# A change to a kernel

A Trainium2 kernel in Tile. Each change is traced through the code before it is run; then its result is given, and at the end why.

## The inputs

From the reference program:

~~~python
kernel_name = 'mk_adj_resnorm_d2_adj_512_871908'
def setup_inputs(seed: int = 0):
    np.random.seed(seed)
    _w = jnp.asarray
    def _rec_inputs():
        import jax
        import jax.numpy as jnp
        _gk = jax.random.key(seed)
        x = -0.001547 + 1.001 * jax.random.normal(jax.random.fold_in(_gk, 1), (128, 128, 512), jnp.float32)
        _a = jax.random.bernoulli(jax.random.fold_in(_gk, 2), 0.0625, (128, 128))
        _a = jnp.logical_or(_a, jnp.swapaxes(_a, -1, -2))
        _a = jnp.logical_or(_a, jnp.eye(128, dtype=bool))
        _af = _a.astype(jnp.float32)
        _af = _af * jax.random.uniform(jax.random.fold_in(_gk, 3), (128, 128), jnp.float32, 0.05, 0.237401)
        adj = _af
        return x, adj
    x, adj = _rec_inputs()
    def _L0_gnn_setup():
        import jax, jax.numpy as jnp
        import numpy as np
        key = jax.random.key(seed)
        k1, k2, k3, k4 = jax.random.split(key, 4)
        B, D, N = (4, 128, 512)
        scale = 1.0 / np.sqrt(2 * D)
        x = jax.random.normal(k1, (B, D, N), dtype=jnp.float32)
        W1 = jax.random.normal(k2, (D, D), dtype=jnp.float32) * scale
        W2 = jax.random.normal(k3, (D, D), dtype=jnp.float32) * scale
        b = jax.random.normal(k4, (D,), dtype=jnp.float32) * scale
        return {'x': x, 'W1': W1, 'W2': W2, 'b': b}
    _L0_gnn_all = _L0_gnn_setup()
    _L0_gnn_in = {k: v for k, v in _L0_gnn_all.items() if k in ('b', )}
    del _L0_gnn_all
    def _L1_gnn_setup():
        import jax, jax.numpy as jnp
        import numpy as np
        B, N, D, H = (16, 1025, 512, 8)
        LN_EPS = 1e-05
        def _make_mask(key, n):
            n_proto = n - 1
            adj = jax.random.bernoulli(key, 0.03, (n_proto, n_proto)).astype(jnp.float32)
            adj = jnp.clip(adj + adj.T + jnp.eye(n_proto, dtype=jnp.float32), 0.0, 1.0)
            mask = jnp.zeros((n, n), dtype=jnp.float32)
            mask = mask.at[0, :].set(1.0).at[:, 0].set(1.0)
            mask = mask.at[1:, 1:].set(adj)
            return mask
        key = jax.random.key(seed)
        ks = jax.random.split(key, 7)
        s = 1.0 / np.sqrt(D)
        return {'x': jax.random.normal(ks[0], (B, N, D), dtype=jnp.float32), 'w_qkv': jax.random.uniform(ks[1], (D, 3 * D), dtype=jnp.float32, minval=-s, maxval=s), 'w_proj': jax.random.uniform(ks[2], (D, D), dtype=jnp.float32, minval=-s, maxval=s), 'b_proj': jnp.zeros((D,), dtype=jnp.float32), 'ln_gamma': jnp.ones((D,), dtype=jnp.float32), 'ln_beta': jnp.zeros((D,), dtype=jnp.float32), 'attn_mask': _make_mask(ks[3], N)}
    _L1_gnn_all = _L1_gnn_setup()
    _L1_gnn_in = {k: v for k, v in _L1_gnn_all.items() if k in ('w_qkv', 'w_proj', 'b_proj', 'ln_gamma', 'ln_beta', )}
    del _L1_gnn_all
    return {
        "x": x,
        "adj": adj,
        "L0_gnn_b": _L0_gnn_in["b"],
        "L1_gnn_w_qkv": _L1_gnn_in["w_qkv"],
        "L1_gnn_w_proj": _L1_gnn_in["w_proj"],
        "L1_gnn_b_proj": _L1_gnn_in["b_proj"],
        "L1_gnn_ln_gamma": _L1_gnn_in["ln_gamma"],
        "L1_gnn_ln_beta": _L1_gnn_in["ln_beta"],
    }
~~~

## The kernel

This version passes the check below.

~~~python
from contextlib import ExitStack
import concourse.bass as bass
import concourse.tile as tile
from concourse import mybir
from concourse.masks import make_identity
from concourse._compat import with_exitstack
FP = mybir.dt.float32
FR = mybir.dt.float32r
I32 = mybir.dt.int32
AF = mybir.ActivationFunctionType
ALU = mybir.AluOpType
AX = mybir.AxisListType
H = 8
EPS = 1e-5
MASKED = -1e30
HIGH = -4096
HALF = 4096.0
@with_exitstack
def tile_adj_resnorm_d2(
    ctx: ExitStack,
    tc: tile.TileContext,
    x: bass.AP,
    adj: bass.AP,
    b0: bass.AP,
    w_qkv: bass.AP,
    w_proj: bass.AP,
    b_proj: bass.AP,
    ln_gamma: bass.AP,
    ln_beta: bass.AP,
    out: bass.AP,
):
    nc = tc.nc
    B, T, D = x.shape
    P = 128
    assert T == P and D == 512 and B % 4 == 0
    G = 4
    NG = B // G
    KC = D // P
    HD = D // H
    HP = H // 2
    scale = HD ** -0.5
    const = ctx.enter_context(tc.tile_pool(name="const", bufs=1))
    xpool = ctx.enter_context(tc.tile_pool(name="xpool", bufs=7))
    group = ctx.enter_context(tc.tile_pool(name="group", bufs=1))
    work = ctx.enter_context(tc.tile_pool(name="work", bufs=2))
    small = ctx.enter_context(tc.tile_pool(name="small", bufs=4))
    dram = ctx.enter_context(tc.tile_pool(name="dram", bufs=16, space=bass.MemoryType.DRAM))
    ps_1 = ctx.enter_context(tc.tile_pool(name="ps_1", bufs=4, space=bass.MemoryType.PSUM))
    ps_2 = ctx.enter_context(tc.tile_pool(name="ps_2", bufs=2, space=bass.MemoryType.PSUM))
    xs, x1s, rms, pa, mv0s, pts, hs, forms = {}, {}, {}, {}, {}, {}, {}, {}
    pps, qkTs, vs, pscs, es, ppts, eTs = {}, {}, {}, {}, {}, {}, {}
    pavs, oTs, xbs, pos, os, mv1s, norms = {}, {}, {}, {}, {}, {}, {}
    def load_x(b):
        xt = xpool.tile([P, D], FP, tag="xt", name=f"xt_{b}")
        nc.sync.dma_start(xt, x[b])
        xs[b] = xt
    adj_sb = const.tile([P, P], FP, name="adj_sb")
    nc.scalar.dma_start(adj_sb, adj)
    b0_sb = const.tile([P, 1], FP, name="b0_sb")
    nc.scalar.dma_start(b0_sb, b0.rearrange("(p o) -> p o", o=1))
    ident = const.tile([P, P], FP, name="ident")
    make_identity(nc, ident)
    adjT_ps = ps_1.tile([P, P], FP, tag="ps1", name="adjT_ps")
    nc.tensor.transpose(adjT_ps, adj_sb, ident)
    adjT = const.tile([P, P], FP, name="adjT")
    nc.vector.tensor_copy(adjT, adjT_ps)
    mask = const.tile([P, P], FP, name="mask")
    nc.vector.tensor_scalar(mask, adj_sb, 0.0, MASKED, op0=ALU.is_equal, op1=ALU.mult)
    mask_b = mask[:, None, :].to_broadcast([P, H, P])
    w_h = const.tile([P, KC, 3 * D], FR, name="w_h")
    w_l = const.tile([P, KC, 3 * D], FR, name="w_l")
    w_d = const.tile([P, KC, 3 * D], FR, name="w_d")
    raws = {}
    def part(c):
        if c < KC:
            return w_qkv[c * P : (c + 1) * P, 2 * D :], lambda w: w[:, c, 2 * D :]
        n, k = divmod(c - KC, 2)
        cs = slice(k * D + n * P, k * D + (n + 1) * P)
        return w_qkv[:, cs].rearrange("(c p) f -> p c f", p=P), lambda w: w[:, :, cs]
    def load_w(c):
        raws[c] = work.tile([P, D], FP, tag="o", bufs=5, name=f"wraw_{c}")
        src, _ = part(c)
        nc.sync.dma_start(raws[c] if c < KC else raws[c].rearrange("p (c f) -> p c f", c=KC), src)
    def split_w(c):
        dst = part(c)[1]
        shape = (lambda t: t) if c < KC else lambda t: t.rearrange("p (c f) -> p c f", c=KC)
        raw = raws.pop(c)
        wh = work.tile([P, D], FP, tag="xh", name=f"wh_{c}")
        nc.vector.tensor_scalar(wh.bitcast(I32), raw.bitcast(I32), HIGH, None, op0=ALU.bitwise_and)
        nc.scalar.copy(dst(w_h), shape(wh))
        nc.vector.tensor_tensor(raw, raw, wh, op=ALU.subtract)
        nc.scalar.activation(dst(w_l), shape(raw), AF.Copy, scale=HALF)
        nc.vector.scalar_tensor_tensor(
            dst(w_d), shape(wh), -1.0 / HALF, shape(raw), op0=ALU.mult, op1=ALU.add,
        )
    wproj_sb = const.tile([P, KC, D], FP, name="wproj_sb")
    def row(vec):
        return bass.AP(tensor=vec.tensor, offset=vec.offset, ap=[[0, P], [1, D]])
    bproj_sb = const.tile([P, D], FP, name="bproj_sb")
    gamma_sb = const.tile([P, D], FP, name="gamma_sb")
    mhalf = const.tile([P, G], FP, name="mhalf")
    nc.vector.memset(mhalf, -0.5)
    nc.scalar.activation(mhalf, mhalf, AF.Copy)
    def load_rest():
        nc.sync.dma_start(wproj_sb, w_proj.rearrange("(c p) f -> p c f", p=P))
        nc.sync.dma_start(bproj_sb, row(b_proj))
        nc.sync.dma_start(gamma_sb, row(ln_gamma))
    def norm_of(mv, n, name):
        ve = small.tile([P, n], FP, tag=f"ve{n}", name=f"ve_{name}")
        nc.gpsimd.tensor_scalar(ve, mv[:, :, 1], EPS, None, op0=ALU.add)
        r = small.tile([P, n], FP, tag=f"rstd{n}", name=f"rstd_{name}")
        nc.gpsimd.tensor_tensor(r, ve, mhalf[:, :n], op=ALU.pow)
        return r
    def shift_of(mv, r, n, name):
        nm = small.tile([P, n], FP, tag=f"nm{n}", name=f"nm_{name}")
        nc.gpsimd.tensor_scalar(nm, mv[:, :, 0], -1.0, None, op0=ALU.mult)
        nc.gpsimd.tensor_tensor(nm, nm, r, op=ALU.mult)
        return nm
    def stats(mv, src, name):
        st = small.tile([P, 6], FP, tag="bnst", name=f"st_{name}")
        nc.vector.bn_stats(st, src)
        nc.vector.bn_aggr(mv, st)
    def conv(b):
        g, i = divmod(b, G)
        if i == 0:
            rms[g] = small.tile([P, G], FP, tag="rm", name=f"rm_{g}")
        pa[b] = ps_1.tile([P, D], FP, tag="ps1", name=f"pa_{b}")
        nc.tensor.matmul(pa[b], adjT, xs[b], start=True, stop=True)
    def conv_max(b):
        g, i = divmod(b, G)
        nc.vector.tensor_reduce(rms[g][:, i : i + 1], pa.pop(b), AX.X, ALU.max)
    def relu_0(b, n):
        g, i = divmod(b, G)
        r = rms[g][:, i : i + n]
        nc.gpsimd.tensor_scalar(r, r, b0_sb, 0.0, op0=ALU.add, op1=ALU.max)
        if i == 0:
            mv0s[g] = small.tile([P, G, 2], FP, tag="mv0", name=f"mv0_{g}")
    def add_0(b):
        g, i = divmod(b, G)
        nc.scalar.activation(xs[b], xs[b], AF.Identity, bias=rms[g][:, i : i + 1])
    def stats_0(b):
        g, i = divmod(b, G)
        stats(mv0s[g][:, i, :], xs[b], f"0_{b}")
    def rstd_0(b, n):
        g, i = divmod(b, G)
        mv = mv0s[g][:, i : i + n, :]
        rstd = norm_of(mv, n, f"0_{b}")
        nm = shift_of(mv, rstd, n, f"0_{b}")
        for k in range(n):
            norms[b + k, 0] = rstd[:, k : k + 1], nm[:, k : k + 1]
    def norm_0(b):
        rstd, nm = norms.pop((b, 0))
        nc.scalar.activation(xs[b], xs[b], AF.Identity, bias=nm, scale=rstd)
    def keep_0(b):
        x1s[b] = dram.tile([P, D], FP, tag="x1", name=f"x1_{b}")
        nc.sync.dma_start(x1s[b], xs[b])
    def transpose_x(b):
        g, i = divmod(b, G)
        pts[b] = ps_1.tile([P, KC, P], FP, tag="ps1", name=f"ptx_{b}")
        xt = xs[b]
        for c in range(KC):
            nc.tensor.transpose(pts[b][:, c, :], xt[:, c * P : (c + 1) * P], ident)
    def split_x(b):
        g, i = divmod(b, G)
        if i == 0:
            forms[g] = [
                group.tile([P, KC, G, P], FR, tag=f"x{n}", name=f"x{n}_{g}") for n in "hld"
            ]
        fh, fl, fd = (f[:, :, i, :] for f in forms[g])
        pt = pts.pop(b)
        xh = work.tile([P, KC, P], FP, tag="xh", name=f"xh_{b}")
        nc.vector.tensor_scalar(xh.bitcast(I32), pt.bitcast(I32), HIGH, None, op0=ALU.bitwise_and)
        hs[b] = fh, xh
        nc.vector.tensor_tensor(fl, pt, xh, op=ALU.subtract)
        nc.vector.scalar_tensor_tensor(
            fd, fl.bitcast(FP), -HALF, xh, op0=ALU.mult, op1=ALU.add,
        )
    def split_high(b):
        nc.scalar.copy(*hs.pop(b))
    def product(key, two, terms):
        if two:
            pp = ps_2.tile([P, 2, D], FP, tag="ps2", name=f"pp_{key}")
            pm, pd = pp[:, 0, :], pp[:, 1, :]
        else:
            pm = ps_1.tile([P, D], FP, tag="ps1", name=f"pm_{key}")
            pd = ps_1.tile([P, D], FP, tag="ps1", name=f"pd_{key}")
        for kc in range(KC):
            h, l, _ = terms(kc)
            nc.tensor.matmul(pm, *h, start=(kc == 0), stop=False)
            nc.tensor.matmul(pm, *l, start=False, stop=(kc == KC - 1))
        for kc in range(KC):
            nc.tensor.matmul(pd, *terms(kc)[2], start=(kc == 0), stop=(kc == KC - 1))
        pps[key] = pm, pd
    def dense(g, j):
        parts = [*zip(forms[g], (w_h, w_l, w_d))]
        if j < G:
            product((g, j), j % 2 == 0, lambda kc: [(f[:, kc, j, :], w[:, kc, 2 * D :]) for f, w in parts])
            return
        c, k = divmod(j - G, 2)
        cs = slice(k * D + c * P, k * D + (c + 1) * P)
        product(
            (g, j), j % 2 == 0,
            lambda kc: [(w[:, kc, cs], f[:, kc].rearrange("p g t -> p (g t)")) for f, w in parts],
        )
    def dense_to(g, j):
        if g not in vs:
            vs[g] = group.tile([P, G, D], FP, tag="v", bufs=2, name=f"v_{g}")
            qkTs[g] = group.tile([P, 2 * KC, G, P], FP, tag="qkT", name=f"qkT_{g}")
        if j < G:
            return vs[g][:, j, :]
        c, k = divmod(j - G, 2)
        return qkTs[g][:, k * KC + c].rearrange("p g t -> p (g t)")
    def dense_main(g, j):
        nc.scalar.activation(dense_to(g, j), pps[g, j][0], AF.Copy, scale=1.0 + 1.0 / HALF)
    def dense_rest(g, j):
        dst = dense_to(g, j)
        nc.vector.tensor_tensor(dst, dst, pps.pop((g, j))[1], op=ALU.add)
    def scores(b):
        g, i = divmod(b, G)
        qkT = qkTs[g]
        pscs[b] = psc = ps_2.tile([P, 2, HP, P], FP, tag="ps2", name=f"psc_{b}")
        for hp in range(HP):
            for s in range(2):
                hs = slice(s * HD, (s + 1) * HD)
                nc.tensor.matmul(
                    psc[:, s, hp, :], qkT[hs, hp, i, :], qkT[hs, KC + hp, i, :],
                    start=True, stop=True,
                )
    def masked(b):
        e = work.tile([P, H, P], FP, tag="e", bufs=4, name=f"e_{b}")
        nc.vector.scalar_tensor_tensor(
            e, pscs.pop(b).rearrange("p s a m -> p (s a) m"), scale, mask_b,
            op0=ALU.mult, op1=ALU.add,
        )
        es[b] = e
    def row_max(b):
        nmax = small.tile([P, H], FP, tag="nmax", name=f"nmax_{b}")
        nc.vector.tensor_reduce(nmax, es[b], AX.X, ALU.max, negate=True)
        es[b] = es[b], nmax
    def exps(b):
        e, nmax = es[b]
        sums = small.tile([P, H], FP, tag="sums", name=f"sums_{b}")
        for j in range(H):
            nc.scalar.activation(
                e[:, j, :], e[:, j, :], AF.Exp, bias=nmax[:, j : j + 1],
                accum_out=sums[:, j : j + 1],
            )
        es[b] = e, sums
    def weights(b):
        e, sums = es[b]
        nc.vector.reciprocal(sums, sums)
        nc.vector.tensor_tensor(e, e, sums[:, :, None].to_broadcast([P, H, P]), op=ALU.mult)
    def transpose_e(b):
        e, _ = es.pop(b)
        ppts[b] = ps_2.tile([P, H, P], FP, tag="ps2", name=f"ppt_{b}")
        for j in range(H):
            nc.tensor.transpose(ppts[b][:, j, :], e[:, j, :], ident)
    def weights_T(b):
        eTs[b] = work.tile([P, H, P], FP, tag="eT", bufs=1, name=f"eT_{b}")
        nc.scalar.copy(eTs[b], ppts.pop(b))
    def attend(b):
        g, i = divmod(b, G)
        eT = eTs.pop(b)
        pavs[b] = ps_1.tile([P, HP, P], FP, tag="ps1", name=f"pav_{b}")
        for hp in range(HP):
            for s in range(2):
                h = 2 * hp + s
                nc.tensor.matmul(
                    pavs[b][s * HD : (s + 1) * HD, hp, :], vs[g][:, i, h * HD : (h + 1) * HD],
                    eT[:, s * HP + hp, :], start=True, stop=True,
                )
    def heads(b):
        oTs[b] = work.tile([P, HP, P], FP, tag="oT", name=f"oT_{b}")
        nc.scalar.copy(oTs[b], pavs.pop(b))
    def residual(b):
        xbs[b] = work.tile([P, D], FP, tag="xb", bufs=4, name=f"xb_{b}")
        nc.sync.dma_start(xbs[b], x1s.pop(b))
    def residual_beta(b):
        nc.gpsimd.dma_start(xbs[b], row(ln_beta), accum_op=ALU.add)
    def project(b):
        oT = oTs.pop(b)
        pos[b] = ps_1.tile([P, D], FP, tag="ps1", name=f"po_{b}")
        for c in range(KC):
            nc.tensor.matmul(
                pos[b], oT[:, c, :], wproj_sb[:, c, :], start=(c == 0), stop=(c == KC - 1),
            )
    def projected(b):
        os[b] = work.tile([P, D], FP, tag="o", bufs=5, name=f"o_{b}")
        nc.vector.tensor_tensor(os[b], pos.pop(b), bproj_sb, op=ALU.add)
        if b < B - G:
            nc.gpsimd.dma_start(xbs[b], os[b], accum_op=ALU.add)
    def stats_1(b):
        mv1s[b] = small.tile([P, 1, 2], FP, tag="mv1", name=f"mv1_{b}")
        stats(mv1s[b][:, 0, :], os[b], f"1_{b}")
        norms[b, 1] = norm_of(mv1s[b], 1, f"1_{b}")
    def norm_1(b):
        o = os[b]
        if b >= B - G:
            nc.vector.tensor_tensor(xbs[b], xbs[b], o, op=ALU.add)
        nc.vector.scalar_tensor_tensor(
            o, o, mv1s.pop(b)[:, 0, 0:1], gamma_sb, op0=ALU.subtract, op1=ALU.mult,
        )
        nc.vector.scalar_tensor_tensor(
            o, o, norms.pop((b, 1)), xbs.pop(b), op0=ALU.mult, op1=ALU.add,
        )
    def stats_2(b):
        mv = small.tile([P, 1, 2], FP, tag="mv2", name=f"mv2_{b}")
        stats(mv[:, 0, :], os[b], f"2_{b}")
        rstd = norm_of(mv, 1, f"2_{b}")
        norms[b, 2] = rstd, shift_of(mv, rstd, 1, f"2_{b}")
    def norm_2(b):
        o = os.pop(b)
        rstd, nm = norms.pop((b, 2))
        nc.scalar.activation(o, o, AF.Identity, bias=nm, scale=rstd)
        nc.sync.dma_start(out[b], o)
    plan = []
    def at(place, f, *a):
        plan.append((place, len(plan), f, a))
    CHUNK, DENSE, STEP = 2.8, 33.9, 7.85
    PERIOD = DENSE + G * STEP
    def normed(b, u, v, w, z):
        at(u, stats_1, b)
        at(v, norm_1, b)
        at(w, stats_2, b)
        at(z, norm_2, b)
    def attention(g, t, step):
        for i in range(G):
            u = t + step * i
            now, last, nxt, far = (
                (lambda place, f, *a, k=k: at(u + place, f, (g + k) * G + i, *a))
                if 0 <= g + k < NG else (lambda *a: None)
                for k in (0, -1, 1, 2)
            )
            back = 4.45 - step if i else 0.0
            last(back, transpose_e)
            last(back + 1.1, weights_T)
            now(1.4 if i else 2.3, scores)
            now(2.6 if i else 3.4, masked)
            now(3.5, row_max)
            now(6.3, exps)
            if g >= 0:
                nxt(2.5 if i else 1.0, transpose_x)
                nxt(3.0 if i else 1.5, split_x)
                nxt(4.6, split_high)
            if g >= 0:
                far(-20.0, load_x)
                far((1.3, 2.9, 2.9, 4.9)[i], conv)
                far((2.2, 3.8, 3.8, 5.8)[i], conv_max)
            last(3.5, attend)
            last(4.4, heads)
            last(5.4, project)
            last(8.8, projected)
            last(-12.0, residual)
            last(-8.0, residual_beta)
            if NG - 1 <= g:
                v = u + 8.9 if g == NG else u + 12.5 + 2.0 * i
                normed((g - 1) * G + i, v, v + 1.5, v + 3.1, v + (8.6 if g == NG else 5.6))
                now(10.0, weights)
    def dense_steps(g, js, t):
        for n, j in enumerate(js):
            u = t + CHUNK * n
            at(u, dense, g, j)
            at(u + 1.9, dense_main, g, j)
            at(u + CHUNK, dense_rest, g, j)
    def beside_dense(g, t):
        if g + 1 < NG:
            b = (g + 1) * G
            u = t if g else t + 19.5
            at(u - 1.0, relu_0, b, G)
            for i in range(G):
                at(u + 0.6 + 1.3 * i, add_0, b + i)
                at(u + 1.3 + 1.3 * i, stats_0, b + i)
            at(u + 6.5, rstd_0, b, G)
            for i in range(G):
                at(u + 9.0 + 1.0 * i, norm_0, b + i)
                at(u + 10.0 + 1.0 * i, keep_0, b + i)
        for i in range(G):
            if g > 0:
                at(t + 6.0 + 3.0 * i, weights, (g - 1) * G + i)
            if g > 1:
                u = t + (10.0 + 5.0 * i if g < NG - 1 else (4.0, 9.0, 14.0, 27.6)[i])
                normed((g - 2) * G + i, u, u + 2.0, u + 3.5, u + 6.0)
    for b in range(G):
        at(-20, load_x, b)
        u = -15 + 1.75 * b
        at(u, conv, b)
        at(u + 1.8, conv_max, b)
        at(u + 2.5, relu_0, b, 1)
        at(u + 2.9, add_0, b)
        at(u + 3.6, stats_0, b)
        at(u + 4.5, rstd_0, b, 1)
        at(u + 6.0, norm_0, b)
        at(u + 7.0, keep_0, b)
        at(u + 7.0, transpose_x, b)
        at(u + 8.2 + 0.7 * b, split_x, b)
        at(u + 8.9 + 0.7 * b, split_high, b)
        if b < 3:
            at(-16, load_x, G + b)
        else:
            at(2, load_x, G + b)
        at(11.1, conv, G + b)
        at(12 + b, conv_max, G + b)
    places = [-10.5, -8.9, -7.2, -4.9] + [5 + 3.0 * n for n in range(2 * KC)]
    for c, place in enumerate(places):
        at(places[c - 5] + 0.1 if c >= 5 else -19, load_w, c)
        at(place, split_w, c)
    at(places[-1], load_rest)
    for g in range(NG):
        t = PERIOD * g
        beside_dense(g, t)
        if g < NG - 1:
            dense_steps(g, range(3 * KC), t)
            attention(g, t + DENSE, STEP)
        else:
            dense_steps(g, range(G, 3 * KC), t)
            t += 2 * KC * CHUNK + 0.4
            attention(g, t, 6.6)
            t += G * 6.6
            dense_steps(g, range(G), t)
            attention(NG, t + G * CHUNK + 0.4, 5.6)
    def run(steps, engines):
        with tc.manual_schedule(engines=engines):
            for _, _, f, a in steps:
                f(*a)
    plan.sort(key=lambda p: p[:2])
    run([p for p in plan if p[0] < 0], None)
    run([p for p in plan if p[0] >= 0], {mybir.EngineType.PE, mybir.EngineType.Activation})
_INS = [
    "x", "adj", "L0_gnn_b", "L1_gnn_w_qkv", "L1_gnn_w_proj", "L1_gnn_b_proj",
    "L1_gnn_ln_gamma", "L1_gnn_ln_beta",
]
def kernel(**inputs):
    import numpy as _np
    import concourse.bacc as _bacc
    import concourse.tile as _tile
    from concourse.bass_utils import run_bass_kernel_spmd as _run
    nc = _bacc.Bacc("TRN2", target_bir_lowering=False, num_devices=1)
    arrays, args = {}, []
    for name in _INS:
        a = _np.ascontiguousarray(inputs[name])
        arrays[f"in_{name}_dram"] = a
        args.append(nc.dram_tensor(f"in_{name}_dram", a.shape, mybir.dt.from_np(a.dtype), kind="ExternalInput").ap())
    args.append(nc.dram_tensor("out_dram", inputs["x"].shape, FP, kind="ExternalOutput").ap())
    with _tile.TileContext(nc) as tc:
        tile_adj_resnorm_d2(tc, *args)
    r = _run(nc, [arrays], core_ids=[0])
    return r.results[0]["out_dram"]
~~~

## The check

Each version is built for the chip and then run in the instruction-level simulator with its race detector on. The run must end, and the outputs must be finite and agree with the reference within bounds. A version can fail by a data race, a semaphore race, a deadlock, NaN or inf, wrong values, a read of memory that it has not written, or a refusal by the build. The simulator fills memory that was never written with NaN and refuses most reads of bytes that still belong to an earlier tile. Tile gives a tile its slot at its first write; tiles of one tag take their slots in the order in which the code first writes them, while other ready work may be reordered; a deadlock over slots is found when the kernel is built.

## Change 1, to the kernel above

~~~diff
--- before.py
+++ after.py
@@ -40,21 +40,21 @@
     HP = H // 2
     scale = HD ** -0.5
     const = ctx.enter_context(tc.tile_pool(name="const", bufs=1))
-    xpool = ctx.enter_context(tc.tile_pool(name="xpool", bufs=7))
+    xpool = ctx.enter_context(tc.tile_pool(name="xpool", bufs=6))
     group = ctx.enter_context(tc.tile_pool(name="group", bufs=1))
     work = ctx.enter_context(tc.tile_pool(name="work", bufs=2))
     small = ctx.enter_context(tc.tile_pool(name="small", bufs=4))
     dram = ctx.enter_context(tc.tile_pool(name="dram", bufs=16, space=bass.MemoryType.DRAM))
     ps_1 = ctx.enter_context(tc.tile_pool(name="ps_1", bufs=4, space=bass.MemoryType.PSUM))
     ps_2 = ctx.enter_context(tc.tile_pool(name="ps_2", bufs=2, space=bass.MemoryType.PSUM))
-    xs, x1s, rms, pa, mv0s, pts, hs, forms = {}, {}, {}, {}, {}, {}, {}, {}
+    xs, x1s, rms, pa, mv0s, pts, hs = {}, {}, {}, {}, {}, {}, {}
     pps, qkTs, vs, pscs, es, ppts, eTs = {}, {}, {}, {}, {}, {}, {}
-    pavs, oTs, xbs, pos, os, mv1s, norms = {}, {}, {}, {}, {}, {}, {}
+    pavs, oTs, xbs, os, mv1s, norms = {}, {}, {}, {}, {}, {}
     def load_x(b):
         xt = xpool.tile([P, D], FP, tag="xt", name=f"xt_{b}")
         nc.sync.dma_start(xt, x[b])
         xs[b] = xt
-    adj_sb = const.tile([P, P], FP, name="adj_sb")
+    adj_sb = work.tile([P, D], FP, tag="xh", name="adj_sb")[:, :P]
     nc.scalar.dma_start(adj_sb, adj)
     b0_sb = const.tile([P, 1], FP, name="b0_sb")
     nc.scalar.dma_start(b0_sb, b0.rearrange("(p o) -> p o", o=1))
@@ -70,40 +70,47 @@
     w_h = const.tile([P, KC, 3 * D], FR, name="w_h")
     w_l = const.tile([P, KC, 3 * D], FR, name="w_l")
     w_d = const.tile([P, KC, 3 * D], FR, name="w_d")
+    p_h = const.tile([P, KC, D], FR, name="p_h")
+    p_l = const.tile([P, KC, D], FR, name="p_l")
+    p_d = const.tile([P, KC, D], FR, name="p_d")
+    qkv_forms, proj_forms = (w_h, w_l, w_d), (p_h, p_l, p_d)
     raws = {}
     def part(c):
         if c < KC:
-            return w_qkv[c * P : (c + 1) * P, 2 * D :], lambda w: w[:, c, 2 * D :]
+            return w_qkv[c * P : (c + 1) * P, 2 * D :], [w[:, c, 2 * D :] for w in qkv_forms]
+        if c >= 3 * KC:
+            c -= 3 * KC
+            return w_proj[c * P : (c + 1) * P, :], [w[:, c, :] for w in proj_forms]
         n, k = divmod(c - KC, 2)
         cs = slice(k * D + n * P, k * D + (n + 1) * P)
-        return w_qkv[:, cs].rearrange("(c p) f -> p c f", p=P), lambda w: w[:, :, cs]
+        return w_qkv[:, cs].rearrange("(c p) f -> p c f", p=P), [w[:, :, cs] for w in qkv_forms]
+    def shaped(c, t):
+        return t.rearrange("p (c f) -> p c f", c=KC) if KC <= c < 3 * KC else t
     def load_w(c):
-        raws[c] = work.tile([P, D], FP, tag="o", bufs=5, name=f"wraw_{c}")
-        src, _ = part(c)
-        nc.sync.dma_start(raws[c] if c < KC else raws[c].rearrange("p (c f) -> p c f", c=KC), src)
+        if c < 3 * KC:
+            raws[c] = work.tile([P, H * P], FP, tag="e", bufs=4, name=f"wraw_{c}")[:, :D]
+        else:
+            raws[c] = work.tile([P, D], FP, tag="o", bufs=4, name=f"wraw_{c}")
+        nc.sync.dma_start(shaped(c, raws[c]), part(c)[0])
     def split_w(c):
-        dst = part(c)[1]
-        shape = (lambda t: t) if c < KC else lambda t: t.rearrange("p (c f) -> p c f", c=KC)
+        _, (dst_h, dst_l, dst_d) = part(c)
         raw = raws.pop(c)
         wh = work.tile([P, D], FP, tag="xh", name=f"wh_{c}")
         nc.vector.tensor_scalar(wh.bitcast(I32), raw.bitcast(I32), HIGH, None, op0=ALU.bitwise_and)
-        nc.scalar.copy(dst(w_h), shape(wh))
+        nc.scalar.copy(dst_h, shaped(c, wh))
         nc.vector.tensor_tensor(raw, raw, wh, op=ALU.subtract)
-        nc.scalar.activation(dst(w_l), shape(raw), AF.Copy, scale=HALF)
+        nc.scalar.activation(dst_l, shaped(c, raw), AF.Copy, scale=HALF)
         nc.vector.scalar_tensor_tensor(
-            dst(w_d), shape(wh), -1.0 / HALF, shape(raw), op0=ALU.mult, op1=ALU.add,
-        )
-    wproj_sb = const.tile([P, KC, D], FP, name="wproj_sb")
+            dst_d, shaped(c, wh), -1.0 / HALF, shaped(c, raw), op0=ALU.mult, op1=ALU.add,
+        )
     def row(vec):
         return bass.AP(tensor=vec.tensor, offset=vec.offset, ap=[[0, P], [1, D]])
-    bproj_sb = const.tile([P, D], FP, name="bproj_sb")
     gamma_sb = const.tile([P, D], FP, name="gamma_sb")
     mhalf = const.tile([P, G], FP, name="mhalf")
     nc.vector.memset(mhalf, -0.5)
+    square = const.tile([P, D], mybir.dt.bfloat16, name="square")
     nc.scalar.activation(mhalf, mhalf, AF.Copy)
-    def load_rest():
-        nc.sync.dma_start(wproj_sb, w_proj.rearrange("(c p) f -> p c f", p=P))
-        nc.sync.dma_start(bproj_sb, row(b_proj))
+    def load_gamma():
         nc.sync.dma_start(gamma_sb, row(ln_gamma))
     def norm_of(mv, n, name):
         ve = small.tile([P, n], FP, tag=f"ve{n}", name=f"ve_{name}")
@@ -123,7 +130,7 @@
     def conv(b):
         g, i = divmod(b, G)
         if i == 0:
-            rms[g] = small.tile([P, G], FP, tag="rm", name=f"rm_{g}")
+            rms[g] = small.tile([P, G], FP, tag="rm", bufs=2, name=f"rm_{g}")
         pa[b] = ps_1.tile([P, D], FP, tag="ps1", name=f"pa_{b}")
         nc.tensor.matmul(pa[b], adjT, xs[b], start=True, stop=True)
     def conv_max(b):
@@ -133,21 +140,31 @@
         g, i = divmod(b, G)
         r = rms[g][:, i : i + n]
         nc.gpsimd.tensor_scalar(r, r, b0_sb, 0.0, op0=ALU.add, op1=ALU.max)
+    def add_0(b):
+        g, i = divmod(b, G)
         if i == 0:
-            mv0s[g] = small.tile([P, G, 2], FP, tag="mv0", name=f"mv0_{g}")
-    def add_0(b):
-        g, i = divmod(b, G)
-        nc.scalar.activation(xs[b], xs[b], AF.Identity, bias=rms[g][:, i : i + 1])
+            mv0s[g] = [small.tile([P, G], FP, tag=f"{n}0", bufs=2, name=f"{n}0_{g}") for n in ("sum", "ssq")]
+        nc.scalar.activation(
+            xs[b], xs[b], AF.Identity, bias=rms[g][:, i : i + 1], accum_out=mv0s[g][0][:, i : i + 1],
+        )
+    def mean_0(b, n):
+        g, i = divmod(b, G)
+        m = mv0s[g][0][:, i : i + n]
+        nc.gpsimd.tensor_scalar(m, m, -1.0 / D, None, op0=ALU.mult)
     def stats_0(b):
         g, i = divmod(b, G)
-        stats(mv0s[g][:, i, :], xs[b], f"0_{b}")
+        nc.scalar.activation(
+            square, xs[b], AF.Square, bias=mv0s[g][0][:, i : i + 1],
+            accum_out=mv0s[g][1][:, i : i + 1],
+        )
     def rstd_0(b, n):
         g, i = divmod(b, G)
-        mv = mv0s[g][:, i : i + n, :]
-        rstd = norm_of(mv, n, f"0_{b}")
-        nm = shift_of(mv, rstd, n, f"0_{b}")
+        nmean, ssq = (m[:, i : i + n] for m in mv0s[g])
+        nc.gpsimd.tensor_scalar(ssq, ssq, 1.0 / D, EPS, op0=ALU.mult, op1=ALU.add)
+        nc.gpsimd.tensor_tensor(ssq, ssq, mhalf[:, :n], op=ALU.pow)
+        nc.gpsimd.tensor_tensor(nmean, nmean, ssq, op=ALU.mult)
         for k in range(n):
-            norms[b + k, 0] = rstd[:, k : k + 1], nm[:, k : k + 1]
+            norms[b + k, 0] = ssq[:, k : k + 1], nmean[:, k : k + 1]
     def norm_0(b):
         rstd, nm = norms.pop((b, 0))
         nc.scalar.activation(xs[b], xs[b], AF.Identity, bias=nm, scale=rstd)
@@ -160,23 +177,20 @@
         xt = xs[b]
         for c in range(KC):
             nc.tensor.transpose(pts[b][:, c, :], xt[:, c * P : (c + 1) * P], ident)
-    def split_x(b):
-        g, i = divmod(b, G)
-        if i == 0:
-            forms[g] = [
-                group.tile([P, KC, G, P], FR, tag=f"x{n}", name=f"x{n}_{g}") for n in "hld"
-            ]
-        fh, fl, fd = (f[:, :, i, :] for f in forms[g])
-        pt = pts.pop(b)
-        xh = work.tile([P, KC, P], FP, tag="xh", name=f"xh_{b}")
-        nc.vector.tensor_scalar(xh.bitcast(I32), pt.bitcast(I32), HIGH, None, op0=ALU.bitwise_and)
-        hs[b] = fh, xh
-        nc.vector.tensor_tensor(fl, pt, xh, op=ALU.subtract)
+    x_forms = [group.tile([P, KC, G, P], FR, name=f"x_{n}") for n in "hld"]
+    def split(key, src, dsts):
+        fh, fl, fd = dsts
+        xh = work.tile([P, KC, P], FP, tag="xh", name=f"xh_{key}")
+        nc.vector.tensor_scalar(xh.bitcast(I32), src.bitcast(I32), HIGH, None, op0=ALU.bitwise_and)
+        hs[key] = fh, xh
+        nc.vector.tensor_tensor(fl, src, xh, op=ALU.subtract)
         nc.vector.scalar_tensor_tensor(
             fd, fl.bitcast(FP), -HALF, xh, op0=ALU.mult, op1=ALU.add,
         )
-    def split_high(b):
-        nc.scalar.copy(*hs.pop(b))
+    def split_x(b):
+        split(b, pts.pop(b), [f[:, :, b % G, :] for f in x_forms])
+    def split_high(key):
+        nc.scalar.copy(*hs.pop(key))
     def product(key, two, terms):
         if two:
             pp = ps_2.tile([P, 2, D], FP, tag="ps2", name=f"pp_{key}")
@@ -192,9 +206,9 @@
             nc.tensor.matmul(pd, *terms(kc)[2], start=(kc == 0), stop=(kc == KC - 1))
         pps[key] = pm, pd
     def dense(g, j):
-        parts = [*zip(forms[g], (w_h, w_l, w_d))]
+        parts = [*zip(x_forms, qkv_forms)]
         if j < G:
-            product((g, j), j % 2 == 0, lambda kc: [(f[:, kc, j, :], w[:, kc, 2 * D :]) for f, w in parts])
+            product((g, j), False, lambda kc: [(f[:, kc, j, :], w[:, kc, 2 * D :]) for f, w in parts])
             return
         c, k = divmod(j - G, 2)
         cs = slice(k * D + c * P, k * D + (c + 1) * P)
@@ -203,11 +217,12 @@
             lambda kc: [(w[:, kc, cs], f[:, kc].rearrange("p g t -> p (g t)")) for f, w in parts],
         )
     def dense_to(g, j):
-        if g not in vs:
-            vs[g] = group.tile([P, G, D], FP, tag="v", bufs=2, name=f"v_{g}")
+        if j < G:
+            if (g, j) not in vs:
+                vs[g, j] = group.tile([P, D], FP, tag="v", bufs=5, name=f"v_{g}_{j}")
+            return vs[g, j]
+        if g not in qkTs:
             qkTs[g] = group.tile([P, 2 * KC, G, P], FP, tag="qkT", name=f"qkT_{g}")
-        if j < G:
-            return vs[g][:, j, :]
         c, k = divmod(j - G, 2)
         return qkTs[g][:, k * KC + c].rearrange("p g t -> p (g t)")
     def dense_main(g, j):
@@ -260,33 +275,43 @@
         nc.scalar.copy(eTs[b], ppts.pop(b))
     def attend(b):
         g, i = divmod(b, G)
-        eT = eTs.pop(b)
+        eT, v = eTs.pop(b), vs.pop((g, i))
         pavs[b] = ps_1.tile([P, HP, P], FP, tag="ps1", name=f"pav_{b}")
         for hp in range(HP):
             for s in range(2):
                 h = 2 * hp + s
                 nc.tensor.matmul(
-                    pavs[b][s * HD : (s + 1) * HD, hp, :], vs[g][:, i, h * HD : (h + 1) * HD],
+                    pavs[b][s * HD : (s + 1) * HD, hp, :], v[:, h * HD : (h + 1) * HD],
                     eT[:, s * HP + hp, :], start=True, stop=True,
                 )
     def heads(b):
-        oTs[b] = work.tile([P, HP, P], FP, tag="oT", name=f"oT_{b}")
-        nc.scalar.copy(oTs[b], pavs.pop(b))
+        oTs[b] = [work.tile([P, HP, P], FR, tag=f"o{n}", bufs=1, name=f"o{n}_{b}") for n in "hld"]
+        split(("o", b), pavs.pop(b), oTs[b])
     def residual(b):
-        xbs[b] = work.tile([P, D], FP, tag="xb", bufs=4, name=f"xb_{b}")
+        xbs[b] = work.tile([P, D], FP, tag="xb", bufs=3, name=f"xb_{b}")
         nc.sync.dma_start(xbs[b], x1s.pop(b))
     def residual_beta(b):
         nc.gpsimd.dma_start(xbs[b], row(ln_beta), accum_op=ALU.add)
     def project(b):
-        oT = oTs.pop(b)
-        pos[b] = ps_1.tile([P, D], FP, tag="ps1", name=f"po_{b}")
-        for c in range(KC):
-            nc.tensor.matmul(
-                pos[b], oT[:, c, :], wproj_sb[:, c, :], start=(c == 0), stop=(c == KC - 1),
+        parts = [*zip(oTs.pop(b), proj_forms)]
+        product(("o", b), b % G != 0, lambda kc: [(f[:, kc, :], w[:, kc, :]) for f, w in parts])
+    def projected_main(b):
+        os[b] = work.tile([P, D], FP, tag="o", bufs=4, name=f"o_{b}")
+        if b < B - G:
+            nc.scalar.activation(os[b], pps["o", b][0], AF.Copy, scale=1.0 + 1.0 / HALF)
+        else:
+            nc.vector.scalar_tensor_tensor(
+                os[b], pps["o", b][0], 1.0 + 1.0 / HALF, xs["bias"], op0=ALU.mult, op1=ALU.add,
             )
-    def projected(b):
-        os[b] = work.tile([P, D], FP, tag="o", bufs=5, name=f"o_{b}")
-        nc.vector.tensor_tensor(os[b], pos.pop(b), bproj_sb, op=ALU.add)
+    def projected_rest(b):
+        nc.vector.tensor_tensor(os[b], os[b], pps.pop(("o", b))[1], op=ALU.add)
+    def bias(b):
+        if b < B - G:
+            nc.gpsimd.dma_start(os[b], row(b_proj), accum_op=ALU.add)
+    def load_bias():
+        xs["bias"] = xpool.tile([P, D], FP, tag="xt", name="bias")
+        nc.sync.dma_start(xs["bias"], row(b_proj))
+    def residual_o(b):
         if b < B - G:
             nc.gpsimd.dma_start(xbs[b], os[b], accum_op=ALU.add)
     def stats_1(b):
@@ -316,61 +341,75 @@
     plan = []
     def at(place, f, *a):
         plan.append((place, len(plan), f, a))
-    CHUNK, DENSE, STEP = 2.8, 33.9, 7.85
-    PERIOD = DENSE + G * STEP
+    CHUNK = 2.8
+    STARTS = [0.0, 7.3, 17.4, 27.5, 34.8]
+    DENSE = (2 * KC + 2) * CHUNK
+    PERIOD = DENSE + STARTS[-1]
     def normed(b, u, v, w, z):
+        at(u - 14.0, residual, b)
+        at(u - 10.0, residual_beta, b)
+        at(u - 4.0, residual_o, b)
         at(u, stats_1, b)
         at(v, norm_1, b)
         at(w, stats_2, b)
         at(z, norm_2, b)
-    def attention(g, t, step):
+    def projection(b, u):
+        at(u, project, b)
+        at(u + 1.9, projected_main, b)
+        at(u + 2.8, projected_rest, b)
+        at(u + 3.0, bias, b)
+    def attention(g, t, starts):
         for i in range(G):
-            u = t + step * i
+            u = t + starts[i]
             now, last, nxt, far = (
                 (lambda place, f, *a, k=k: at(u + place, f, (g + k) * G + i, *a))
                 if 0 <= g + k < NG else (lambda *a: None)
                 for k in (0, -1, 1, 2)
             )
-            back = 4.45 - step if i else 0.0
-            last(back, transpose_e)
-            last(back + 1.1, weights_T)
-            now(1.4 if i else 2.3, scores)
-            now(2.6 if i else 3.4, masked)
+            last(0.0, transpose_e)
+            last(1.0, weights_T)
+            now(0.95, scores)
+            now(2.1, masked)
             now(3.5, row_max)
             now(6.3, exps)
-            if g >= 0:
-                nxt(2.5 if i else 1.0, transpose_x)
-                nxt(3.0 if i else 1.5, split_x)
-                nxt(4.6, split_high)
-            if g >= 0:
-                far(-20.0, load_x)
-                far((1.3, 2.9, 2.9, 4.9)[i], conv)
-                far((2.2, 3.8, 3.8, 5.8)[i], conv_max)
-            last(3.5, attend)
-            last(4.4, heads)
-            last(5.4, project)
-            last(8.8, projected)
-            last(-12.0, residual)
-            last(-8.0, residual_beta)
+            nxt(2.0, transpose_x)
+            nxt(2.5, split_x)
+            nxt(3.3, split_high)
+            u += 2.5
+            if i and 0 < g:
+                projection((g - 1) * G + i - 1, u)
+                u += 2.8
+            last(0.0, attend)
+            last(1.0, heads)
+            last(1.7, lambda b: split_high(("o", b)))
+            u += 1.0
+            if 0 < g < NG - 1 and i < G - 1:
+                dense_step(g, i + 1, u)
+                u += 2.8
+            far(-20.0, load_x)
+            far(0.0, conv)
+            far(1.0, conv_max)
             if NG - 1 <= g:
                 v = u + 8.9 if g == NG else u + 12.5 + 2.0 * i
                 normed((g - 1) * G + i, v, v + 1.5, v + 3.1, v + (8.6 if g == NG else 5.6))
                 now(10.0, weights)
+    def dense_step(g, j, u):
+        at(u, dense, g, j)
+        at(u + 1.9, dense_main, g, j)
+        at(u + CHUNK, dense_rest, g, j)
     def dense_steps(g, js, t):
         for n, j in enumerate(js):
-            u = t + CHUNK * n
-            at(u, dense, g, j)
-            at(u + 1.9, dense_main, g, j)
-            at(u + CHUNK, dense_rest, g, j)
+            dense_step(g, j, t + CHUNK * n)
     def beside_dense(g, t):
         if g + 1 < NG:
             b = (g + 1) * G
             u = t if g else t + 19.5
             at(u - 1.0, relu_0, b, G)
             for i in range(G):
-                at(u + 0.6 + 1.3 * i, add_0, b + i)
-                at(u + 1.3 + 1.3 * i, stats_0, b + i)
-            at(u + 6.5, rstd_0, b, G)
+                at(u + 0.6 + 0.9 * i, add_0, b + i)
+                at(u + 5.0 + 0.9 * i, stats_0, b + i)
+            at(u + 4.5, mean_0, b, G)
+            at(u + 8.0, rstd_0, b, G)
             for i in range(G):
                 at(u + 9.0 + 1.0 * i, norm_0, b + i)
                 at(u + 10.0 + 1.0 * i, keep_0, b + i)
@@ -387,6 +426,7 @@
         at(u + 1.8, conv_max, b)
         at(u + 2.5, relu_0, b, 1)
         at(u + 2.9, add_0, b)
+        at(u + 3.3, mean_0, b, 1)
         at(u + 3.6, stats_0, b)
         at(u + 4.5, rstd_0, b, 1)
         at(u + 6.0, norm_0, b)
@@ -394,30 +434,47 @@
         at(u + 7.0, transpose_x, b)
         at(u + 8.2 + 0.7 * b, split_x, b)
         at(u + 8.9 + 0.7 * b, split_high, b)
-        if b < 3:
+        if b < 2:
             at(-16, load_x, G + b)
         else:
             at(2, load_x, G + b)
         at(11.1, conv, G + b)
         at(12 + b, conv_max, G + b)
-    places = [-10.5, -8.9, -7.2, -4.9] + [5 + 3.0 * n for n in range(2 * KC)]
+    places = [-10.5, -8.9, -7.2, -4.9] + [5 + 3.0 * n for n in range(2 * KC)] + [45, 50, 55, 60]
     for c, place in enumerate(places):
         at(places[c - 5] + 0.1 if c >= 5 else -19, load_w, c)
         at(place, split_w, c)
-    at(places[-1], load_rest)
+    at(places[3 * KC - 1], load_gamma)
+    at(PERIOD * (NG - 1), load_bias)
+    t = 0.0
     for g in range(NG):
-        t = PERIOD * g
         beside_dense(g, t)
+        if g == 0:
+            dense_steps(g, range(3 * KC), t)
+            t += 3 * KC * CHUNK
+            attention(g, t, (0.0, 4.5, 9.0, 13.5))
+            t += 18.0
+            continue
+        chunks = [*range(G, 3 * KC)]
+        dense_steps(g, chunks[:1], t)
+        t += CHUNK
+        if g > 1:
+            projection((g - 1) * G - 1, t)
+            t += CHUNK
+        dense_steps(g, chunks[1:], t)
+        t += len(chunks[1:]) * CHUNK
         if g < NG - 1:
-            dense_steps(g, range(3 * KC), t)
-            attention(g, t + DENSE, STEP)
+            dense_step(g, 0, t)
+            t += CHUNK
+            attention(g, t, STARTS)
+            t += STARTS[-1]
         else:
-            dense_steps(g, range(G, 3 * KC), t)
-            t += 2 * KC * CHUNK + 0.4
-            attention(g, t, 6.6)
-            t += G * 6.6
+            attention(g, t, (0.0, 3.6, 10.0, 16.4))
+            t += 22.8
+            projection(g * G - 1, t + 2.8)
             dense_steps(g, range(G), t)
-            attention(NG, t + G * CHUNK + 0.4, 5.6)
+            attention(NG, t + (G + 1) * CHUNK + 0.4, (0.0, 3.0, 8.5, 14.0))
+            projection(B - 1, t + (G + 1) * CHUNK + 0.4 + 23.0)
     def run(steps, engines):
         with tc.manual_schedule(engines=engines):
             for _, _, f, a in steps:
~~~

### Trace

**Step 1. The diff by hunk.**
- `xpool` goes from 7 to 6 slots. `adj_sb` moves to tag `xh`.
- New consts `p_h`, `p_l`, `p_d`, and bf16 `square`. `wproj_sb` and `bproj_sb` are gone.
- `part` serves c = 12..15 from `w_proj`. `load_w` uses tag `e` (c < 12) or `o` (4 slots).
- `rm` gets 2 slots. Statistics 0 come from `accum_out` on ACT into tags `sum0` and `ssq0`, with `mean_0` on GpSimd.
- `x_forms` is one permanent set. `split` is shared with the heads.
- `v` becomes 5 slots of [P, D], keyed (g, j).
- `oh`, `ol`, `od` have one slot each. `xb` has 3 slots, `o` has 4. The projection uses `product`, and the bias comes by accumulating DMA or from an `xt` tile.
- The schedule is new: `STARTS`, u moving inside `attention`, dense steps and projections interleaved, accumulated t.

**Step 2. SBUF bytes per partition.** Const: 1536 (ident, adjT, mask) + 64 + 73728 + 24576 + 2048 + 1024 = 102976. xpool: 12288. Group: 24576 + 10240 + 16384 = 51200. Work: xh 4096, e 16384, o 8192, eT 4096, oh/ol/od 6144, xb 6144 = 45056. Small: eight tags × 4 × 32 = 1024, `rm` 64, `sum0` and `ssq0` 128, so 1216. The sum is 212736 against about 212,800 (about 208 KiB). It fits by less than 100 bytes, if nothing unseen is allocated.

**Step 3. The projection's arithmetic.** `pm` = xh·wh + 4096·xl·wl and `pd` = (xh − 4096·xl)(wl − wh/4096). Then pm(1 + 1/4096) + pd expands to (xh + xl)(wh + wl). Bias is added once: by `bias(b)` for b < 124, by `xs["bias"]` for b ≥ 124. Correct.

**Step 4. Weight loads on tag `e`.** Five loads stand at −19 with four slots. `load_w(4)` needs `split_w(0)` at −10.5, whose input raw 0 is queued earlier. `load_w(8)` at −4.8 needs `split_w(4)` at 5, in the second block. Nothing at or before 5 on DVE or ACT needs a DMA behind it: `keep_0(2)`, `keep_0(3)`, `load_x(6)` and `load_x(7)` serve later uses. No cycle shows in the printed order, though how `manual_schedule` joins blocks is not printed. Raws 12..15 take `o` from 14.1 on and are split by 60, before `project(0)` near 86.6.

**Step 5. Is `x_forms` overwritten too early?** In attention(g), step i, `split_x` writes column i of the next group, while `dense_step(g, i + 1, u)` reads column i+1, which is split only one step later. Column 0 is read by `dense_step(g, 0, t)` before attention. The order holds.

**Step 6. `v`, 5 slots.** v_0_0..3 and v_1_0 fill them. v_1_1 is first written at start+5.4, after `attend(0)` at 2.5. Steps 1 and 2 repeat that, and `attend(3)` precedes v_2_0. No cycle.

**Step 7. `o` and the single o forms.** `projected_main` and `norm_2` are both in ordered ACT code. For a middle g, `norm_2` stands at t+16, 21, 26, 31, and the first new `projected_main` at t+28+7.3+2.5+1.9 = t+39.7. In each step `project(b)` at +2.5 frees the forms before `heads(b+1)` at +6.3. For i = 3 the projection is at the next t+2.8. Both close.

**Step 8. `xt`, 6 slots.** `conv(10)` needs xt_10, hence the slot of xt_4. `transpose_x(4)` at 33.6+2.0 precedes `conv(10)` at 33.6+9+3.5. The last step needs xt_5, transposed in step 1. The bias tile comes after xt_127. Fine.

**Step 9. Statistics 0 within a group.** `add_0` stands at u+0.6..3.3, `mean_0` at 4.5, `stats_0` at 5.0..7.7, `rstd_0` at 8.0. Each reads columns already written under the same name. ScalarE takes [P,1] bias and accumulator operands, as the Trainium skill's page on ScalarE says.

**Step 10. Are all four maxima in `rm` before `relu_0(b, G)`?** The reader is `at(u - 1.0, relu_0, b, G)` with `u = t if g else t+19.5`. It covers `rms[g][:, 0:4]`. The writers are `conv_max` calls.
- g = 0 reads group 1: `conv_max` at 12, 13, 14, 15 and relu at 18.5. Ordered.
- g = 1 reads group 2, b = 8..11. t for attention(0) is 12·2.8 = 33.6, with starts (0, 4.5, 9, 13.5). u gets `+= 2.5`, no projection, then `+= 1.0`, and `far(1.0, conv_max)` adds 1.0. So `conv_max` 8, 9, 10, 11 stand at 38.1, 42.6, 47.1, 51.6. After `t += 18.0`, t = 51.6 and relu stands at 50.6, ahead of `conv_max(11)`.

**Step 11. Is that only group 2?** Middle g, i = 3: 27.5 + 2.5 + 2.8 + 1.0 = 33.8 for `conv`, 34.8 for `conv_max`. `STARTS[-1]` is 34.8, so relu stands at 33.8, again one unit early. In the old plan `conv_max` stood at 3·7.85+5.8 = 29.35 and relu at 31.4−1.0 = 30.4, which was right.

**Step 12. What the early relu meets.** `run` calls the functions in sorted order, so the GpSimd `tensor_scalar(r, r, b0_sb, ...)` on rm_2 columns 0..3 is traced before column 3 has any writer. Dependencies follow code order, so Tile makes `conv_max(11)` wait for the relu rather than the reverse. `rm` has `bufs=2`, so rm_2 takes rm_0's slot and column 3 still holds rm_0's bytes. That is a read of another tile's data on every schedule. If it were let through, `conv_max(11)` would leave the raw maximum without b0 and relu, and values would be wrong from b = 11 on.

**Step 13. PSUM neighbours, briefly.** `product` takes two `ps1` tiles or one `ps2` tile. ACT reads `pm` and DVE then reads `pd`. Where both halves lie in one `ps2` tile they are different banks, and `dense_rest` also waits on the same `dst`. The heads' split is all DVE on `pav`. Nothing is found there.

**Step 14. Weighing.** The space sum is tight but fits, and the slot chains show no cycle. The certain fault is `relu_0(8, 4)` reading column 3 of rm_2 before `conv_max(11)` writes it. The forecast is a refused read of another tile's bytes, met before any comparison of values.

Verdict before the run: it reads memory that it has not written, or goes out of bounds (chance of passing: 4 in 100).

### Result

The version read memory that it had not written, or went out of bounds.

~~~text
RuntimeError: Attempt to read data for sbuf tensor rm_2_592 (id: 81) accessed memory that's potentially conflicting with
  - rm_0_131 (line 133, id: 34)
~~~

## Trying a fix

Steps 10 to 12 found this: `rm_2_592` is the tile `relu_0(8, 4)` reads too early, and `rm_0_131` the earlier owner of its slot. The relu must follow the fourth `conv_max` and precede `add_0`; moving its one call mends every later group too.

~~~diff
--- before.py
+++ after.py
@@ -405,5 +405,5 @@
             b = (g + 1) * G
             u = t if g else t + 19.5
-            at(u - 1.0, relu_0, b, G)
+            at(u + 0.3, relu_0, b, G)
             for i in range(G):
                 at(u + 0.6 + 0.9 * i, add_0, b + i)
~~~

For g from 1 on, the last `conv_max` stands at t and the first `add_0` at t + 0.6, so a relu at t + 0.3 lies between them; for g = 0 it stands at 19.8, after 15. The added wait of ScalarE on the last maximum closes no cycle, since `conv(11)` and its kind come earlier. No tile grows. The remaining risk is a fault hidden later, in the o forms, the accumulating DMAs or the tail; their printed places agree. Chance of passing: 85 in 100.

The patched version passed the check.

The pass confirms steps 10 to 12 and the move of one call: the patch cures the fault. It was not run on a chip. It adds only the order that the data need: the relu, and `add_0` behind it, now wait for the fourth maximum. No part of the change is given up, and no other place shows this slip. That 0.3 is the smallest safe margin is not shown.

## Why change 1 failed

The order in which the functions are called fixes the dependencies: a reader called before its writer makes the writer wait for it, never the reverse. This comes from the code, where `run` calls in sorted order. Before the change the last `conv_max` of each group from group 2 on sorted 1.05 units ahead of the relu, and only that margin protected it.

A chip would be harmed too, not run: `conv_max` would overwrite column 3 after the relu, so `add_0` would use a maximum without `b0_sb` and without the clamp.

The trace in hindsight. Steps 10 to 12 decided it, and they hold. Step 7 is too wide: its ordered ACT code covers `projected_main` only for b < 124; for the last group it runs on DVE, which the second block does not order. Step 13 is too wide in the same way: for b ≥ 124 it is DVE, not ACT, that reads `pm`. Of the values that step 12 calls wrong from b = 11 on, only the last of each group, b = 11, 15 and so on, would be wrong, since columns 0 to 2 are written before the relu.

Step 4 left open how `manual_schedule` joins its two blocks, which is not printed, and step 2 rested on no unseen allocation. The patched version was built and ran to the end, so neither space nor a slot deadlock stops it; that covers the slot chains of steps 4, 6, 7 and 8. Its outputs agree with the reference within bounds, which bears out the product expansion of step 3 (`b_proj` is zero in these inputs, so not the bias), and the check found no fault of the kind that step 13 looked for.

To carry over. When a schedule that fixes call order is retimed, compute the place of the last per-batch writer and of the group-wide reader for the first, a middle and the last group, and require every writer to sort first.
